# Rework of cross-engine handshakes in the pipelined DLRM tower: counting semaphores with starting credits, earlier one-hot id prefetch, and a later MLP slot in the block schedule

A Trainium2 kernel in raw Bass, reviewed for correctness before it was run.

## The reference

~~~python
import numpy as np
import jax
import jax.numpy as jnp
def _softmax(x, axis=-1):
    return jax.nn.softmax(x, axis=axis)
def _gelu(x):
    return jax.nn.gelu(x, approximate=True)
def _silu(x):
    return jax.nn.silu(x)
def _sigmoid(x):
    return jax.nn.sigmoid(x)
def _layernorm(x, axis=-1, eps=1e-05):
    m = jnp.mean(x, axis=axis, keepdims=True)
    v = jnp.var(x, axis=axis, keepdims=True)
    return (x - m) / jnp.sqrt(v + eps)
def _scatter_add(tgt, idx, src, axis=0):
    return tgt.at[idx].add(src)
def _segment_sum(src, seg, n):
    return jax.ops.segment_sum(src, seg, n)
kernel_name = 'mk_dlrm_tower_d1_rec_r8_2e50d0'
def setup_inputs(seed: int=0):
    np.random.seed(seed)
    _w = jnp.asarray
    def _rec_inputs():
        import jax
        import jax.numpy as jnp
        _tk = jax.random.key(seed)
        dense_ctx = jax.random.normal(jax.random.fold_in(_tk, 190), (2048, 16), jnp.float32)
        ids = jnp.stack([jax.random.randint(jax.random.fold_in(_tk, 200 + f), (2048,), 0, v, jnp.int32) for f, v in enumerate([1250, 12500, 1000, 1000, 1250, 1250, 1000, 1000, 1000, 125000, 12500, 12500, 1000, 12500, 1250, 12500, 1000, 1250, 1250, 1000, 12500, 1250, 1000, 12500, 1000, 12500, 1000])], axis=1)
        tbl_0 = 0.05 * jax.random.normal(jax.random.fold_in(_tk, 500 + 0), (1250, 128), jnp.float32)
        tbl_1 = 0.05 * jax.random.normal(jax.random.fold_in(_tk, 500 + 1), (12500, 128), jnp.float32)
        tbl_2 = 0.05 * jax.random.normal(jax.random.fold_in(_tk, 500 + 2), (1000, 128), jnp.float32)
        tbl_3 = 0.05 * jax.random.normal(jax.random.fold_in(_tk, 500 + 3), (1000, 128), jnp.float32)
        tbl_4 = 0.05 * jax.random.normal(jax.random.fold_in(_tk, 500 + 4), (1250, 128), jnp.float32)
        tbl_5 = 0.05 * jax.random.normal(jax.random.fold_in(_tk, 500 + 5), (1250, 128), jnp.float32)
        tbl_6 = 0.05 * jax.random.normal(jax.random.fold_in(_tk, 500 + 6), (1000, 128), jnp.float32)
        tbl_7 = 0.05 * jax.random.normal(jax.random.fold_in(_tk, 500 + 7), (1000, 128), jnp.float32)
        tbl_8 = 0.05 * jax.random.normal(jax.random.fold_in(_tk, 500 + 8), (1000, 128), jnp.float32)
        tbl_9 = 0.05 * jax.random.normal(jax.random.fold_in(_tk, 500 + 9), (125000, 128), jnp.float32)
        tbl_10 = 0.05 * jax.random.normal(jax.random.fold_in(_tk, 500 + 10), (12500, 128), jnp.float32)
        tbl_11 = 0.05 * jax.random.normal(jax.random.fold_in(_tk, 500 + 11), (12500, 128), jnp.float32)
        tbl_12 = 0.05 * jax.random.normal(jax.random.fold_in(_tk, 500 + 12), (1000, 128), jnp.float32)
        tbl_13 = 0.05 * jax.random.normal(jax.random.fold_in(_tk, 500 + 13), (12500, 128), jnp.float32)
        tbl_14 = 0.05 * jax.random.normal(jax.random.fold_in(_tk, 500 + 14), (1250, 128), jnp.float32)
        tbl_15 = 0.05 * jax.random.normal(jax.random.fold_in(_tk, 500 + 15), (12500, 128), jnp.float32)
        tbl_16 = 0.05 * jax.random.normal(jax.random.fold_in(_tk, 500 + 16), (1000, 128), jnp.float32)
        tbl_17 = 0.05 * jax.random.normal(jax.random.fold_in(_tk, 500 + 17), (1250, 128), jnp.float32)
        tbl_18 = 0.05 * jax.random.normal(jax.random.fold_in(_tk, 500 + 18), (1250, 128), jnp.float32)
        tbl_19 = 0.05 * jax.random.normal(jax.random.fold_in(_tk, 500 + 19), (1000, 128), jnp.float32)
        tbl_20 = 0.05 * jax.random.normal(jax.random.fold_in(_tk, 500 + 20), (12500, 128), jnp.float32)
        tbl_21 = 0.05 * jax.random.normal(jax.random.fold_in(_tk, 500 + 21), (1250, 128), jnp.float32)
        tbl_22 = 0.05 * jax.random.normal(jax.random.fold_in(_tk, 500 + 22), (1000, 128), jnp.float32)
        tbl_23 = 0.05 * jax.random.normal(jax.random.fold_in(_tk, 500 + 23), (12500, 128), jnp.float32)
        tbl_24 = 0.05 * jax.random.normal(jax.random.fold_in(_tk, 500 + 24), (1000, 128), jnp.float32)
        tbl_25 = 0.05 * jax.random.normal(jax.random.fold_in(_tk, 500 + 25), (12500, 128), jnp.float32)
        tbl_26 = 0.05 * jax.random.normal(jax.random.fold_in(_tk, 500 + 26), (1000, 128), jnp.float32)
        _rk = jax.random.fold_in(_tk, 7)
        W_top1 = 0.0521996 * jax.random.normal(jax.random.fold_in(_tk, 801), (367, 512), jnp.float32)
        W_top2 = 0.0441942 * jax.random.normal(jax.random.fold_in(_tk, 802), (512, 256), jnp.float32)
        W_top3 = 0.0625 * jax.random.normal(jax.random.fold_in(_tk, 803), (256, 1), jnp.float32)
        b_top1 = jnp.zeros((512,), jnp.float32)
        b_top2 = jnp.zeros((256,), jnp.float32)
        return (dense_ctx, ids, tbl_0, tbl_1, tbl_2, tbl_3, tbl_4, tbl_5, tbl_6, tbl_7, tbl_8, tbl_9, tbl_10, tbl_11, tbl_12, tbl_13, tbl_14, tbl_15, tbl_16, tbl_17, tbl_18, tbl_19, tbl_20, tbl_21, tbl_22, tbl_23, tbl_24, tbl_25, tbl_26, W_top1, b_top1, W_top2, b_top2, W_top3)
    dense_ctx, ids, tbl_0, tbl_1, tbl_2, tbl_3, tbl_4, tbl_5, tbl_6, tbl_7, tbl_8, tbl_9, tbl_10, tbl_11, tbl_12, tbl_13, tbl_14, tbl_15, tbl_16, tbl_17, tbl_18, tbl_19, tbl_20, tbl_21, tbl_22, tbl_23, tbl_24, tbl_25, tbl_26, W_top1, b_top1, W_top2, b_top2, W_top3 = _rec_inputs()
    def _L0_rec_setup():
        import jax, jax.numpy as jnp
        import numpy as np
        def _tri_indices(num_feas):
            return np.array([i * num_feas + j for j in range(1, num_feas) for i in range(j)], dtype=np.int32)
        key = jax.random.key(seed)
        batch, num_feas, embed_dim = (2048, 27, 128)
        inputs = jax.random.normal(key, (batch, num_feas, embed_dim), dtype=jnp.float32)
        return {'inputs': inputs, 'num_feas': num_feas}
    _L0_rec_all = _L0_rec_setup()
    _L0_rec_in = {k: v for k, v in _L0_rec_all.items() if k in ()}
    del _L0_rec_all
    return {'dense_ctx': dense_ctx, 'ids': ids, 'tbl_0': tbl_0, 'tbl_1': tbl_1, 'tbl_2': tbl_2, 'tbl_3': tbl_3, 'tbl_4': tbl_4, 'tbl_5': tbl_5, 'tbl_6': tbl_6, 'tbl_7': tbl_7, 'tbl_8': tbl_8, 'tbl_9': tbl_9, 'tbl_10': tbl_10, 'tbl_11': tbl_11, 'tbl_12': tbl_12, 'tbl_13': tbl_13, 'tbl_14': tbl_14, 'tbl_15': tbl_15, 'tbl_16': tbl_16, 'tbl_17': tbl_17, 'tbl_18': tbl_18, 'tbl_19': tbl_19, 'tbl_20': tbl_20, 'tbl_21': tbl_21, 'tbl_22': tbl_22, 'tbl_23': tbl_23, 'tbl_24': tbl_24, 'tbl_25': tbl_25, 'tbl_26': tbl_26, 'W_top1': W_top1, 'b_top1': b_top1, 'W_top2': W_top2, 'b_top2': b_top2, 'W_top3': W_top3}
def reference(dense_ctx, ids, tbl_0, tbl_1, tbl_2, tbl_3, tbl_4, tbl_5, tbl_6, tbl_7, tbl_8, tbl_9, tbl_10, tbl_11, tbl_12, tbl_13, tbl_14, tbl_15, tbl_16, tbl_17, tbl_18, tbl_19, tbl_20, tbl_21, tbl_22, tbl_23, tbl_24, tbl_25, tbl_26, W_top1, b_top1, W_top2, b_top2, W_top3):
    import jax
    import jax.numpy as jnp
    def _L0_rec_ref(inputs, num_feas):
        import jax, jax.numpy as jnp
        import numpy as np
        def _tri_indices(num_feas):
            return np.array([i * num_feas + j for j in range(1, num_feas) for i in range(j)], dtype=np.int32)
        dot = jnp.einsum('bnd,bmd->bnm', inputs, inputs)
        idx = jnp.asarray(_tri_indices(num_feas))
        flat = dot.reshape(inputs.shape[0], num_feas * num_feas)
        return flat[:, idx]
    e = jnp.stack([tbl_0[ids[:, 0]], tbl_1[ids[:, 1]], tbl_2[ids[:, 2]], tbl_3[ids[:, 3]], tbl_4[ids[:, 4]], tbl_5[ids[:, 5]], tbl_6[ids[:, 6]], tbl_7[ids[:, 7]], tbl_8[ids[:, 8]], tbl_9[ids[:, 9]], tbl_10[ids[:, 10]], tbl_11[ids[:, 11]], tbl_12[ids[:, 12]], tbl_13[ids[:, 13]], tbl_14[ids[:, 14]], tbl_15[ids[:, 15]], tbl_16[ids[:, 16]], tbl_17[ids[:, 17]], tbl_18[ids[:, 18]], tbl_19[ids[:, 19]], tbl_20[ids[:, 20]], tbl_21[ids[:, 21]], tbl_22[ids[:, 22]], tbl_23[ids[:, 23]], tbl_24[ids[:, 24]], tbl_25[ids[:, 25]], tbl_26[ids[:, 26]]], axis=1)
    z = _L0_rec_ref(e, 27)
    z = z.reshape(z.shape[0], -1)
    h = jnp.concatenate([z, dense_ctx], axis=1)
    h = jnp.maximum(h @ W_top1 + b_top1, 0.0)
    h = jnp.maximum(h @ W_top2 + b_top2, 0.0)
    y = h @ W_top3
    return y
_drawn_inputs = setup_inputs
def setup_inputs(seed=0):
    import zlib
    import numpy as np
    out = dict(_drawn_inputs(seed))
    spreads = {'b_top1': (0.0, 0.1), 'b_top2': (0.0, 0.1)}
    factors = {}
    for name, (base, spread) in spreads.items():
        noise = np.random.default_rng([zlib.crc32(name.encode()), seed]).standard_normal(out[name].shape)
        drawn = base * np.exp(spread * noise) if base else spread * noise
        out[name] = jnp.asarray(drawn.astype(out[name].dtype))
    for name, factor in factors.items():
        out[name] = (out[name] * factor).astype(out[name].dtype)
    return out
~~~

## The kernel before

This version passed the check below.

~~~python
import concourse.bass as bass
from concourse import mybir
from contextlib import ExitStack
P = 128
BATCH, D = 2048, 128
FEATURES = 27
DENSE = 16
SIZES = [1250, 12500, 1000, 1000, 1250, 1250, 1000, 1000, 1000, 125000, 12500, 12500, 1000, 12500, 1250,
         12500, 1000, 1250, 1250, 1000, 12500, 1250, 1000, 12500, 1000, 12500, 1000]
ONEHOT = [2, 3, 6, 7, 8, 12, 16, 19]
GATHERED = [f for f in range(FEATURES) if f not in ONEHOT]
SLOTS = GATHERED + ONEHOT
NG, NO = len(GATHERED), len(ONEHOT)
BLK = 256
BLOCKS = BATCH // BLK
TILES = BLK // P
QUAD = 4
NQ = BLK // QUAD
PAD = P // QUAD
VOCAB = 1000
CHUNKS = 8
VP = VOCAB // CHUNKS
HALF = CHUNKS // 2
GROUPS = [range(a, min(a + 4, NG)) for a in range(0, NG, 4)]
NGR = len(GROUPS)
PAIRS_OH = NO // 2
LEAD_UNITS = PAIRS_OH
BLOCK_UNITS = TILES * NGR + PAIRS_OH
QUADS_BANK = 4
UNIT_BANKS = 2
UNIT_Q = QUADS_BANK * UNIT_BANKS
UNITS = NQ // UNIT_Q
UNITS_TILE = UNITS // TILES
SQ = FEATURES * FEATURES
H1, H2 = 512, 256
M1, M2 = H1 // P, H2 // P
MLP_STEPS = M1 + M2 + 1
STRIDE = FEATURES + 1
KMAX = 13
I_CHUNKS = [(0, 9), (9, 18), (18, 26)]
DENSE_HALF = DENSE // 2
DENSE_AT = 9 * KMAX
FAR_AT = 8 * KMAX
K_ROWS = [DENSE_AT + DENSE_HALF, DENSE_AT + DENSE_HALF, FAR_AT + 13]
def onehot_unit(v):
    return NGR + v if v < 2 else 2 * NGR + v
def tile_unit(q, last):
    return q * (NGR + (0 if last else 2))
def build(nc, ids_gather, ids_onehot, dense, tables, w1, b1, w2, b2, w3, y):
    f32, f32r, i32 = mybir.dt.float32, mybir.dt.float32r, mybir.dt.int32
    ALU = mybir.AluOpType
    ACT = mybir.ActivationFunctionType
    dots_dram = nc.dram_tensor("dots_dram", (BLOCKS, SQ, QUAD, NQ), f32).ap()
    with ExitStack() as ctx:
        def sb(name, shape, dt):
            return ctx.enter_context(nc.sbuf_tensor(name, shape, dt))
        def pb(name, shape):
            return ctx.enter_context(nc.psum_tensor(name, shape, f32))
        def sem(name):
            return ctx.enter_context(nc.semaphore(name))
        tab_hi = sb("tab_hi", [P, NO, CHUNKS, D], f32r)
        tab_lo = sb("tab_lo", [P, NO, CHUNKS, D], f32r)
        emb = sb("emb", [P, 2, BLK, PAD], f32)
        rows = sb("rows", [P, TILES, NG, D], f32)
        idx = sb("idx", [P, 2 * TILES, NG], i32)
        idb = sb("idb", [P, 4, BLK], i32)
        mask = sb("mask", [P, 2, HALF, BLK], f32r)
        dots = sb("dots", [P, 2, FEATURES, NQ], f32)
        zT = sb("zT", [P, 2, 3, BLK], f32)
        w1_sb = sb("w1_sb", [P, 3, H1], f32)
        w2_sb = sb("w2_sb", [P, M1, H2], f32)
        w3_sb = sb("w3_sb", [P, M2], f32)
        b1_sb = sb("b1_sb", [P, M1], f32)
        b2_sb = sb("b2_sb", [P, M2], f32)
        h1 = sb("h1", [P, M1, BLK], f32)
        h2 = sb("h2", [P, M2, BLK], f32)
        y_sb = sb("y_sb", [1, 2, BLK], f32)
        ident = sb("ident", [P, P], f32)
        cmp_i = sb("cmp_i", [P, CHUNKS], i32)
        cmp = sb("cmp", [P, CHUNKS], f32)
        staged = emb[0:VP, 1, :, :].rearrange("p a s -> p (a s)").rearrange(
            "p (f n) -> p f n", f=NO)
        emb_ps = pb("emb_ps", [P, 2, 512])
        dots_ps = pb("dots_ps", [P, 2, UNIT_BANKS, 512])
        mlp_ps = pb("mlp_ps", [P, 2, 512])
        table_in = [sem(f"table_in{f}") for f in range(NO)]
        idx_in = [sem(f"idx_in{k}") for k in range(2 * TILES)]
        idb_in = [sem(f"idb_in{k}") for k in range(4)]
        weights_in = sem("weights_in")
        gathered = [[sem(f"gathered{q}_{g}") for g in range(NGR)] for q in range(TILES)]
        ident_zeroed = sem("ident_zeroed")
        ident_ready = sem("ident_ready")
        cmp_iota = sem("cmp_iota")
        cmp_ready = sem("cmp_ready")
        hi_ready = sem("hi_ready")
        lo_ready = sem("lo_ready")
        pads_zero = sem("pads_zero")
        mask_ready = sem("mask_ready")
        mask_used = sem("mask_used")
        tile_full = sem("tile_full")
        emb_ps_empty = sem("emb_ps_empty")
        dots_ps_full = sem("dots_ps_full")
        dots_ps_empty = sem("dots_ps_empty")
        mlp_ps_full = sem("mlp_ps_full")
        mlp_ps_empty = sem("mlp_ps_empty")
        dots_out = [sem(f"dots_out{k}") for k in range(2)]
        z_in = [sem(f"z_in{k}") for k in range(2)]
        y_out = [sem(f"y_out{k}") for k in range(2)]
        block = ctx.enter_context(nc.Block())
        def unit0(b):
            return LEAD_UNITS + BLOCK_UNITS * b
        def run_blocks(engine, step):
            step(0, 0, 0)
            with engine.Fori(0, BLOCKS // 2 - 1) as pair:
                step(2 * pair + 1, 1, pair)
                step(2 * pair + 2, 0, pair + 1)
            step(BLOCKS - 1, 1, BLOCKS // 2 - 1)
        def is_int(x, v):
            return isinstance(x, int) and x == v
        @block.sync
        def _(sp):
            def load_idx(b, parity, nth):
                for q in range(TILES):
                    k = parity * TILES + q
                    sp.dma_start(idx[:, k, :], ids_gather[:, bass.ds((b * TILES + q) * NG, NG)]
                                 ).then_inc(idx_in[k], 16)
            def load_idb(b, f):
                sp.dma_start(idb[:, f % 4, :],
                             ids_onehot[f:f + 1, bass.ds(b * BLK, BLK)].broadcast_to([P, BLK])
                             ).then_inc(idb_in[f % 4], 16)
            def store_y(b, parity):
                sp.wait_ge(mlp_ps_empty, MLP_STEPS * b + MLP_STEPS)
                sp.dma_start(y[0:1, bass.ds(b * BLK, BLK)], y_sb[0:1, parity, :]).then_inc(y_out[parity], 16)
            load_idx(0, 0, 0)
            for f in range(4):
                load_idb(0, f)
            for f in range(NO):
                for a, z in ((0, 112), (112, VP)):
                    sp.dma_start(staged[a:z, f, :],
                                 tables[ONEHOT[f]].rearrange("(p c) d -> p (c d)", c=CHUNKS)[a:z, :]
                                 ).then_inc(table_in[f], 16)
            row = 0
            for c in range(3):
                sp.dma_start(w1_sb[0:K_ROWS[c], c, :], w1[row:row + K_ROWS[c], :]).then_inc(weights_in, 16)
                row += K_ROWS[c]
            sp.dma_start(w2_sb[:, :, :], w2.rearrange("(m p) n -> p m n", p=P)).then_inc(weights_in, 16)
            sp.dma_start(w3_sb[:, :], w3).then_inc(weights_in, 16)
            sp.dma_start(b1_sb[:, :], b1).then_inc(weights_in, 16)
            sp.dma_start(b2_sb[:, :], b2).then_inc(weights_in, 16)
            for f in range(4, NO):
                sp.wait_ge(mask_ready, 2 * (f - 4) + 2)
                load_idb(0, f)
            def step(b, parity, nth):
                last = is_int(b, BLOCKS - 1)
                if not last:
                    if not is_int(b, 0):
                        sp.wait_ge(tile_full, TILES * NGR * b)
                    load_idx(b + 1, 1 - parity, nth)
                    for f in range(NO):
                        sp.wait_ge(mask_ready, 2 * (NO * (b + 1) + f - 4) + 2)
                        load_idb(b + 1, f)
                if not is_int(b, 0):
                    store_y(b - 1, 1 - parity)
                sp.wait_ge(dots_ps_empty, UNITS * b + UNITS)
                square = dots_dram[bass.ds(b, 1), :, :, :].rearrange(
                    "o (i j) s g -> (o i) j s g", j=FEATURES)
                for s in range(QUAD):
                    sp.dma_start(square[:, :, s, :], dots[PAD * s:PAD * s + FEATURES, parity, :, :]
                                 ).then_inc(dots_out[parity], 16)
                if not is_int(b, 0):
                    sp.wait_ge(mlp_ps_full, MLP_STEPS * (b - 1))
                sp.wait_ge(dots_out[parity], 16 * QUAD * (nth + 1))
                flat = dots_dram[bass.ds(b, 1), 0:STRIDE * 26, :, :].rearrange(
                    "o (i c) s g -> (o i) c (s g)", c=STRIDE)
                for c, (a, z) in enumerate(I_CHUNKS):
                    sp.dma_start(zT[0:(z - a) * KMAX, parity, c, :], flat[a:z, 1:KMAX + 1, :]
                                 ).then_inc(z_in[parity], 16)
                sp.dma_start(zT[FAR_AT:FAR_AT + 13, parity, 2, :], flat[0:13, KMAX + 1, :]
                             ).then_inc(z_in[parity], 16)
                for c in range(2):
                    sp.dma_start(zT[DENSE_AT:DENSE_AT + DENSE_HALF, parity, c, :],
                                 dense[c * DENSE_HALF:(c + 1) * DENSE_HALF, bass.ds(b * BLK, BLK)]
                                 ).then_inc(z_in[parity], 16)
            run_blocks(sp, step)
            store_y(BLOCKS - 1, 1)
            for k in range(2):
                sp.wait_ge(y_out[k], 16 * (BLOCKS // 2))
        @block.gpsimd
        def _(pool):
            nc.gpsimd.iota(cmp_i[:, :], pattern=[[1, CHUNKS]], base=0, channel_multiplier=CHUNKS
                           ).then_inc(cmp_iota, 1)
            nc.gpsimd.memset(ident[:, :], 0.0).then_inc(ident_zeroed, 1)
            pool.wait_ge(ident_zeroed, 1)
            nc.gpsimd.affine_select(out=ident[:, :], in_=ident[:, :], compare_op=ALU.not_equal, fill=1.0,
                                    base=0, pattern=[[-1, P]], channel_multiplier=1).then_inc(ident_ready, 1)
            groups_read = pool.alloc_register("groups_read")
            idx_count = [pool.alloc_register(f"idx_count{k}") for k in range(2)]
            for reg in [groups_read] + idx_count:
                pool.reg_mov(reg, 0)
            def step(b, parity, nth):
                pool.reg_add(idx_count[parity], idx_count[parity], 16)
                for q in range(TILES):
                    k = parity * TILES + q
                    for g, group in enumerate(GROUPS):
                        if not is_int(b, 0):
                            pool.reg_add(groups_read, groups_read, 1)
                        pool.wait_ge(ident_ready, 1)
                        if g == 0:
                            pool.wait_ge(idx_in[k], idx_count[parity])
                        if not is_int(b, 0):
                            pool.wait_ge(tile_full, groups_read)
                        for r in group:
                            nc.gpsimd.indirect_dma_start(
                                rows[:, q, r, :], None, tables[GATHERED[r]][:, :],
                                bass.IndirectOffsetOnAxis(idx[:, k, r:r + 1], 0)).then_inc(gathered[q][g], 16)
            run_blocks(pool, step)
        @block.scalar
        def _(act):
            for f in range(NO):
                act.wait_ge(table_in[f], 32)
                nc.scalar.copy(tab_hi[0:VP, f, :, :], staged[:, f, :].rearrange("p (c d) -> p c d", c=CHUNKS)
                               ).then_inc(hi_ready, 1)
            def empty_onehot(b, offset, v, parity):
                act.wait_ge(mask_used, 2 * (NO * b + 2 * v + 2))
                nc.scalar.copy(emb[:, parity, :, NG + 2 * v:NG + 2 * v + 2],
                               emb_ps[:, offset % 2, :].rearrange("p (k b) -> p b k", k=2)
                               ).then_inc(emb_ps_empty, 1)
            def empty_tile(b, parity, q, last):
                for g, group in enumerate(GROUPS):
                    offset = tile_unit(q, last) + g
                    act.wait_ge(tile_full, TILES * NGR * b + NGR * q + g + 1)
                    k = len(group)
                    nc.scalar.copy(emb[:, parity, q * P:(q + 1) * P, group[0]:group[0] + k],
                                   emb_ps[:, offset % 2, 0:k * P].rearrange("p (k b) -> p b k", k=k)
                                   ).then_inc(emb_ps_empty, 1)
            def relu(b, m):
                act.wait_ge(mlp_ps_full, MLP_STEPS * b + m // 2 * 2 + 2)
                if m < M1:
                    out, bias, at = h1[:, m, :], b1_sb[:, m:m + 1], m
                else:
                    out, bias, at = h2[:, m - M1, :], b2_sb[:, m - M1:m - M1 + 1], m - M1
                nc.scalar.activation(out, mlp_ps[:, at // 2, at % 2 * BLK:(at % 2 + 1) * BLK], ACT.Relu,
                                     bias=bias).then_inc(mlp_ps_empty, 1)
            def empty_y(b, parity):
                act.wait_ge(mlp_ps_full, MLP_STEPS * b + MLP_STEPS)
                nc.scalar.copy(y_sb[0:1, parity, :].rearrange("p (g s) -> p g s", s=QUAD),
                               mlp_ps[0:1, 1, 0:BLK].rearrange("p (s g) -> p g s", s=QUAD)
                               ).then_inc(mlp_ps_empty, 1)
            for v in range(PAIRS_OH):
                empty_onehot(0, v, v, 0)
            act.wait_ge(weights_in, 16 * 7)
            act.wait_ge(pads_zero, 1)
            def step(b, parity, nth):
                first, last = is_int(b, 0), is_int(b, BLOCKS - 1)
                empty_tile(b, parity, 0, last)
                if not last:
                    empty_onehot(b + 1, onehot_unit(0), 0, 1 - parity)
                if not first:
                    for m in range(M1 + M2):
                        relu(b - 1, m)
                if not last:
                    empty_onehot(b + 1, onehot_unit(1), 1, 1 - parity)
                if not first:
                    if parity == 1:
                        act.wait_ge(y_out[0], 16 * nth)
                    else:
                        act.wait_ge(y_out[1], 16 * (nth - 1))
                    empty_y(b - 1, 1 - parity)
                empty_tile(b, parity, 1, last)
                if not last:
                    for v in (2, 3):
                        empty_onehot(b + 1, onehot_unit(v), v, 1 - parity)
            run_blocks(act, step)
            for m in range(M1 + M2):
                relu(BLOCKS - 1, m)
            act.wait_ge(y_out[1], 16 * (BLOCKS // 2 - 1))
            empty_y(BLOCKS - 1, 1)
        @block.vector
        def _(dve):
            nc.vector.memset(emb[:, 0, :, FEATURES:PAD], 0.0)
            dve.wait_ge(cmp_iota, 1)
            nc.vector.tensor_copy(cmp[:, :], cmp_i[:, :]).then_inc(cmp_ready, 1)
            dve.wait_ge(cmp_ready, 1)
            def masks(b, f, ids_before):
                dve.wait_ge(idb_in[f % 4], 16 * (ids_before + 1))
                for h in range(2):
                    n = 2 * (NO * b + f) + h
                    if not (isinstance(n, int) and n < 2):
                        dve.wait_ge(mask_used, n - 1)
                    for c in range(HALF):
                        at = h * HALF + c
                        made = nc.vector.tensor_scalar(mask[0:VP, h, c, :], idb[0:VP, f % 4, :],
                                                       cmp[0:VP, at:at + 1], None, ALU.is_equal)
                    made.then_inc(mask_ready, 1)
            for f in range(NO):
                dve.wait_ge(hi_ready, f + 1)
                nc.vector.tensor_tensor(
                    tab_lo[0:VP, f, :, :].rearrange("p c d -> p (c d)"), staged[:, f, :],
                    tab_hi[0:VP, f, :, :].rearrange("p c d -> p (c d)").bitcast(f32),
                    ALU.subtract).then_inc(lo_ready, 1)
                masks(0, f, f // 4)
            dve.wait_ge(lo_ready, NO)
            nc.vector.memset(emb[:, 1, :, FEATURES:PAD], 0.0).then_inc(pads_zero, 1)
            def step(b, parity, nth):
                last = is_int(b, BLOCKS - 1)
                if not is_int(b, 0):
                    dve.wait_ge(dots_out[parity], 16 * QUAD * nth)
                for u in range(UNITS):
                    if not last:
                        masks(b + 1, u, (b + 1) * (NO // 4) + u // 4)
                    dve.wait_ge(dots_ps_full, UNITS * b + u + 1)
                    for s in range(QUAD):
                        a, z = PAD * s, PAD * s + FEATURES
                        src = dots_ps[a:z, u % 2, :, 0:QUADS_BANK * QUAD * FEATURES].rearrange(
                            "p a (c t j) -> p a c t j", c=QUADS_BANK, t=QUAD)[:, :, :, s, :]
                        dst = dots[a:z, parity, :, u * UNIT_Q:(u + 1) * UNIT_Q].rearrange(
                            "p j (a c) -> p a c j", a=UNIT_BANKS)
                        taken = nc.vector.tensor_copy(dst, src)
                    taken.then_inc(dots_ps_empty, 1)
            run_blocks(dve, step)
        @block.tensor
        def _(pe):
            def onehot(b, f, n, offset):
                if f % 2 == 0 and not (isinstance(n, int) and n < 2):
                    pe.wait_ge(emb_ps_empty, n - 1)
                out = emb_ps[:, offset % 2, f % 2 * BLK:(f % 2 + 1) * BLK]
                for h in range(2):
                    pe.wait_ge(mask_ready, 2 * (NO * b + f) + h + 1)
                    for c in range(HALF):
                        at = h * HALF + c
                        nc.tensor.matmul(out, tab_hi[0:VP, f, at, :], mask[0:VP, h, c, :],
                                         start=(at == 0), stop=False)
                        done = nc.tensor.matmul(out, tab_lo[0:VP, f, at, :], mask[0:VP, h, c, :],
                                                start=False, stop=(at == CHUNKS - 1))
                    done.then_inc(mask_used, 1)
            def tile(b, q, nth, last):
                for g, group in enumerate(GROUPS):
                    offset = tile_unit(q, last) + g
                    pe.wait_ge(emb_ps_empty, unit0(b) + offset - 1)
                    pe.wait_ge(gathered[q][g], 16 * len(group) * (b + 1))
                    for i, r in enumerate(group):
                        done = nc.tensor.transpose(emb_ps[:, offset % 2, i * P:(i + 1) * P], rows[:, q, r, :],
                                                   ident[:, :])
                    done.then_inc(tile_full, 1)
            def dot_unit(b, parity, u):
                n = UNITS * b + u
                if not (isinstance(n, int) and n < 2):
                    pe.wait_ge(dots_ps_empty, n - 1)
                for i in range(UNIT_Q):
                    at = (u * UNIT_Q + i) * QUAD
                    col = i % QUADS_BANK * QUAD * FEATURES
                    done = nc.tensor.matmul(
                        dots_ps[:, u % 2, i // QUADS_BANK, col:col + QUAD * FEATURES].rearrange(
                            "p (t j) -> p t j", t=QUAD),
                        emb[:, parity, at:at + QUAD, :], emb[:, parity, at:at + QUAD, 0:FEATURES],
                        start=True, stop=True)
                done.then_inc(dots_ps_full, 1)
            def layer1(b, parity, nth):
                pe.wait_ge(z_in[parity], 16 * 6 * (nth + 1))
                pe.wait_ge(mlp_ps_empty, MLP_STEPS * b)
                for m in range(M1):
                    for c in range(3):
                        done = nc.tensor.matmul(mlp_ps[:, m // 2, m % 2 * BLK:(m % 2 + 1) * BLK],
                                                w1_sb[0:K_ROWS[c], c, m * P:(m + 1) * P],
                                                zT[0:K_ROWS[c], parity, c, :], start=(c == 0), stop=(c == 2))
                    done.then_inc(mlp_ps_full, 1)
            def layer2(b):
                pe.wait_ge(mlp_ps_empty, MLP_STEPS * b + M1)
                for m in range(M2):
                    for c in range(M1):
                        done = nc.tensor.matmul(mlp_ps[:, 0, m * BLK:(m + 1) * BLK],
                                                w2_sb[:, c, m * P:(m + 1) * P], h1[:, c, :],
                                                start=(c == 0), stop=(c == M1 - 1))
                    done.then_inc(mlp_ps_full, 1)
            def layer3(b):
                pe.wait_ge(mlp_ps_empty, MLP_STEPS * b + M1 + M2)
                for c in range(M2):
                    done = nc.tensor.matmul(mlp_ps[0:1, 1, 0:BLK], w3_sb[:, c:c + 1], h2[:, c, :],
                                            start=(c == 0), stop=(c == M2 - 1))
                done.then_inc(mlp_ps_full, 1)
            for f in range(NO):
                pe.wait_ge(lo_ready, f + 1)
                onehot(0, f, f // 2, f // 2)
            pe.wait_ge(ident_ready, 1)
            pe.wait_ge(weights_in, 16 * 7)
            pe.wait_ge(pads_zero, 1)
            def step(b, parity, nth):
                first, last = is_int(b, 0), is_int(b, BLOCKS - 1)
                for q in range(TILES):
                    tile(b, q, nth, last)
                    pe.wait_ge(emb_ps_empty, unit0(b) + tile_unit(q, last) + NGR)
                    for i in range(UNITS_TILE):
                        u = q * UNITS_TILE + i
                        dot_unit(b, parity, u)
                        if not last:
                            v = u // 2
                            onehot(b + 1, u, unit0(b) + onehot_unit(v), onehot_unit(v))
                        if not first and q == 0:
                            if i == 1:
                                layer1(b - 1, 1 - parity, nth - (1 if parity == 0 else 0))
                            if i == 2:
                                layer2(b - 1)
                            if i == 3:
                                layer3(b - 1)
            run_blocks(pe, step)
            layer1(BLOCKS - 1, 1, BLOCKS // 2 - 1)
            layer2(BLOCKS - 1)
            layer3(BLOCKS - 1)
def pair_column(a, c):
    i, j = min(a, c), max(a, c)
    return j * (j - 1) // 2 + i
def layer1_rows():
    pairs = FEATURES * (FEATURES - 1) // 2
    def pair(row):
        return pair_column(SLOTS[row // FEATURES], SLOTS[row % FEATURES])
    order = []
    for c, (a, z) in enumerate(I_CHUNKS):
        order += [pair(STRIDE * i + k) for i in range(a, z) for k in range(1, KMAX + 1)]
        if c < 2:
            order += [pairs + c * DENSE_HALF + i for i in range(DENSE_HALF)]
    order += [pair(STRIDE * i + KMAX + 1) for i in range(13)]
    return order
def kernel(**inputs):
    import numpy as _np
    import concourse.bacc as _bacc
    from concourse import mybir as _mybir
    from concourse.bass_utils import run_bass_kernel_spmd as _run
    nc = _bacc.Bacc("TRN2", target_bir_lowering=False, num_devices=1)
    ids = _np.asarray(inputs["ids"])
    arrays = {
        "ids_gather": ids.reshape(BATCH // P, P, FEATURES)[:, :, GATHERED].transpose(1, 0, 2).reshape(P, -1),
        "ids_onehot": ids[:, ONEHOT].T,
        "dense": _np.asarray(inputs["dense_ctx"]).reshape(BLOCKS, NQ, QUAD, DENSE).transpose(
            3, 0, 2, 1).reshape(DENSE, BATCH),
        "w1": _np.asarray(inputs["W_top1"])[layer1_rows(), :],
        "b1": _np.asarray(inputs["b_top1"]).reshape(M1, P).T,
        "w2": _np.asarray(inputs["W_top2"]),
        "b2": _np.asarray(inputs["b_top2"]).reshape(M2, P).T,
        "w3": _np.asarray(inputs["W_top3"]).reshape(M2, P).T,
    }
    for f in range(FEATURES):
        arrays[f"tbl_{f}"] = _np.asarray(inputs[f"tbl_{f}"])
    arrays = {k: _np.ascontiguousarray(v) for k, v in arrays.items()}
    aps = {k: nc.dram_tensor(k, v.shape, _mybir.dt.from_np(v.dtype), kind="ExternalInput").ap()
           for k, v in arrays.items()}
    y = nc.dram_tensor("y", (1, BATCH), _mybir.dt.float32, kind="ExternalOutput").ap()
    build(nc, aps["ids_gather"], aps["ids_onehot"], aps["dense"], [aps[f"tbl_{f}"] for f in range(FEATURES)],
          aps["w1"], aps["b1"], aps["w2"], aps["b2"], aps["w3"], y)
    r = _run(nc, [arrays], core_ids=[0])
    return r.results[0]["y"].reshape(BATCH, 1)
~~~

## The change

The change loosens the block pipeline. The one-hot ids of the next block's first four features are loaded one step earlier, with a padded extra id block so the last loop trip needs no special case. The MLP of the previous block moves to dot units 3, 4 and 5 on the PE, and ScalarE's evacuations are reordered to match. Buffer reuse of `dots`, `y_sb` and the MLP PSUM is governed by counters that start with credits, so every loop trip uses one linear threshold.

~~~diff
--- before.py
+++ after.py
@@ -104,8 +104,11 @@
         mlp_ps_full = sem("mlp_ps_full")
         mlp_ps_empty = sem("mlp_ps_empty")
         dots_out = [sem(f"dots_out{k}") for k in range(2)]
         z_in = [sem(f"z_in{k}") for k in range(2)]
+        MLP_CREDIT, DOTS_CREDIT, Y_CREDIT = MLP_STEPS, 1, 2
+        dots_stored = sem("dots_stored")
+        y_stored = sem("y_stored")
         y_out = [sem(f"y_out{k}") for k in range(2)]
         block = ctx.enter_context(nc.Block())
         def unit0(b):
             return LEAD_UNITS + BLOCK_UNITS * b
@@ -118,8 +121,10 @@
         def is_int(x, v):
             return isinstance(x, int) and x == v
         @block.sync
         def _(sp):
+            sp.sem_inc(dots_stored, DOTS_CREDIT)
+            sp.sem_inc(y_stored, Y_CREDIT)
             def load_idx(b, parity, nth):
                 for q in range(TILES):
                     k = parity * TILES + q
                     sp.dma_start(idx[:, k, :], ids_gather[:, bass.ds((b * TILES + q) * NG, NG)]
@@ -128,9 +133,9 @@
                 sp.dma_start(idb[:, f % 4, :],
                              ids_onehot[f:f + 1, bass.ds(b * BLK, BLK)].broadcast_to([P, BLK])
                              ).then_inc(idb_in[f % 4], 16)
             def store_y(b, parity):
-                sp.wait_ge(mlp_ps_empty, MLP_STEPS * b + MLP_STEPS)
+                sp.wait_ge(mlp_ps_empty, MLP_CREDIT + MLP_STEPS * (b + 1))
                 sp.dma_start(y[0:1, bass.ds(b * BLK, BLK)], y_sb[0:1, parity, :]).then_inc(y_out[parity], 16)
             load_idx(0, 0, 0)
             for f in range(4):
                 load_idb(0, f)
@@ -146,20 +151,20 @@
             sp.dma_start(w2_sb[:, :, :], w2.rearrange("(m p) n -> p m n", p=P)).then_inc(weights_in, 16)
             sp.dma_start(w3_sb[:, :], w3).then_inc(weights_in, 16)
             sp.dma_start(b1_sb[:, :], b1).then_inc(weights_in, 16)
             sp.dma_start(b2_sb[:, :], b2).then_inc(weights_in, 16)
-            for f in range(4, NO):
+            for f in range(4, NO + 4):
                 sp.wait_ge(mask_ready, 2 * (f - 4) + 2)
-                load_idb(0, f)
+                load_idb(f // NO, f % NO)
             def step(b, parity, nth):
                 last = is_int(b, BLOCKS - 1)
                 if not last:
                     if not is_int(b, 0):
                         sp.wait_ge(tile_full, TILES * NGR * b)
                     load_idx(b + 1, 1 - parity, nth)
-                    for f in range(NO):
+                    for f in range(4, NO + 4):
                         sp.wait_ge(mask_ready, 2 * (NO * (b + 1) + f - 4) + 2)
-                        load_idb(b + 1, f)
+                        load_idb(b + 1 + f // NO, f % NO)
                 if not is_int(b, 0):
                     store_y(b - 1, 1 - parity)
                 sp.wait_ge(dots_ps_empty, UNITS * b + UNITS)
                 square = dots_dram[bass.ds(b, 1), :, :, :].rearrange(
@@ -167,10 +172,14 @@
                 for s in range(QUAD):
                     sp.dma_start(square[:, :, s, :], dots[PAD * s:PAD * s + FEATURES, parity, :, :]
                                  ).then_inc(dots_out[parity], 16)
                 if not is_int(b, 0):
-                    sp.wait_ge(mlp_ps_full, MLP_STEPS * (b - 1))
+                    sp.wait_ge(mlp_ps_empty, MLP_STEPS * b)
                 sp.wait_ge(dots_out[parity], 16 * QUAD * (nth + 1))
+                sp.sem_inc(dots_stored, 1)
+                if not is_int(b, 0):
+                    sp.wait_ge(y_out[1 - parity], 16 * (nth + (1 if parity == 1 else 0)))
+                    sp.sem_inc(y_stored, 1)
                 flat = dots_dram[bass.ds(b, 1), 0:STRIDE * 26, :, :].rearrange(
                     "o (i c) s g -> (o i) c (s g)", c=STRIDE)
                 for c, (a, z) in enumerate(I_CHUNKS):
                     sp.dma_start(zT[0:(z - a) * KMAX, parity, c, :], flat[a:z, 1:KMAX + 1, :]
@@ -184,8 +193,10 @@
             run_blocks(sp, step)
             store_y(BLOCKS - 1, 1)
             for k in range(2):
                 sp.wait_ge(y_out[k], 16 * (BLOCKS // 2))
+            for k in range(4):
+                sp.wait_ge(idb_in[k], 16 * (2 * BLOCKS + 1))
         @block.gpsimd
         def _(pool):
             nc.gpsimd.iota(cmp_i[:, :], pattern=[[1, CHUNKS]], base=0, channel_multiplier=CHUNKS
                            ).then_inc(cmp_iota, 1)
@@ -215,8 +226,9 @@
                                 bass.IndirectOffsetOnAxis(idx[:, k, r:r + 1], 0)).then_inc(gathered[q][g], 16)
             run_blocks(pool, step)
         @block.scalar
         def _(act):
+            act.sem_inc(mlp_ps_empty, MLP_CREDIT)
             for f in range(NO):
                 act.wait_ge(table_in[f], 32)
                 nc.scalar.copy(tab_hi[0:VP, f, :, :], staged[:, f, :].rearrange("p (c d) -> p c d", c=CHUNKS)
                                ).then_inc(hi_ready, 1)
@@ -254,27 +266,28 @@
                 first, last = is_int(b, 0), is_int(b, BLOCKS - 1)
                 empty_tile(b, parity, 0, last)
                 if not last:
                     empty_onehot(b + 1, onehot_unit(0), 0, 1 - parity)
-                if not first:
-                    for m in range(M1 + M2):
-                        relu(b - 1, m)
                 if not last:
                     empty_onehot(b + 1, onehot_unit(1), 1, 1 - parity)
                 if not first:
-                    if parity == 1:
-                        act.wait_ge(y_out[0], 16 * nth)
-                    else:
-                        act.wait_ge(y_out[1], 16 * (nth - 1))
+                    for m in range(M1):
+                        relu(b - 1, m)
+                empty_tile(b, parity, 1, last)
+                if not first:
+                    for m in range(M1, M1 + M2):
+                        relu(b - 1, m)
+                if not last:
+                    empty_onehot(b + 1, onehot_unit(2), 2, 1 - parity)
+                if not first:
+                    act.wait_ge(y_stored, b)
                     empty_y(b - 1, 1 - parity)
-                empty_tile(b, parity, 1, last)
                 if not last:
-                    for v in (2, 3):
-                        empty_onehot(b + 1, onehot_unit(v), v, 1 - parity)
+                    empty_onehot(b + 1, onehot_unit(3), 3, 1 - parity)
             run_blocks(act, step)
             for m in range(M1 + M2):
                 relu(BLOCKS - 1, m)
-            act.wait_ge(y_out[1], 16 * (BLOCKS // 2 - 1))
+            act.wait_ge(y_stored, BLOCKS)
             empty_y(BLOCKS - 1, 1)
         @block.vector
         def _(dve):
             nc.vector.memset(emb[:, 0, :, FEATURES:PAD], 0.0)
@@ -303,9 +316,9 @@
             nc.vector.memset(emb[:, 1, :, FEATURES:PAD], 0.0).then_inc(pads_zero, 1)
             def step(b, parity, nth):
                 last = is_int(b, BLOCKS - 1)
                 if not is_int(b, 0):
-                    dve.wait_ge(dots_out[parity], 16 * QUAD * nth)
+                    dve.wait_ge(dots_stored, b)
                 for u in range(UNITS):
                     if not last:
                         masks(b + 1, u, (b + 1) * (NO // 4) + u // 4)
                     dve.wait_ge(dots_ps_full, UNITS * b + u + 1)
@@ -356,25 +369,25 @@
                         start=True, stop=True)
                 done.then_inc(dots_ps_full, 1)
             def layer1(b, parity, nth):
                 pe.wait_ge(z_in[parity], 16 * 6 * (nth + 1))
-                pe.wait_ge(mlp_ps_empty, MLP_STEPS * b)
+                pe.wait_ge(mlp_ps_empty, MLP_CREDIT + MLP_STEPS * b)
                 for m in range(M1):
                     for c in range(3):
                         done = nc.tensor.matmul(mlp_ps[:, m // 2, m % 2 * BLK:(m % 2 + 1) * BLK],
                                                 w1_sb[0:K_ROWS[c], c, m * P:(m + 1) * P],
                                                 zT[0:K_ROWS[c], parity, c, :], start=(c == 0), stop=(c == 2))
                     done.then_inc(mlp_ps_full, 1)
             def layer2(b):
-                pe.wait_ge(mlp_ps_empty, MLP_STEPS * b + M1)
+                pe.wait_ge(mlp_ps_empty, MLP_CREDIT + MLP_STEPS * b + M1)
                 for m in range(M2):
                     for c in range(M1):
                         done = nc.tensor.matmul(mlp_ps[:, 0, m * BLK:(m + 1) * BLK],
                                                 w2_sb[:, c, m * P:(m + 1) * P], h1[:, c, :],
                                                 start=(c == 0), stop=(c == M1 - 1))
                     done.then_inc(mlp_ps_full, 1)
             def layer3(b):
-                pe.wait_ge(mlp_ps_empty, MLP_STEPS * b + M1 + M2)
+                pe.wait_ge(mlp_ps_empty, MLP_CREDIT + MLP_STEPS * b + M1 + M2)
                 for c in range(M2):
                     done = nc.tensor.matmul(mlp_ps[0:1, 1, 0:BLK], w3_sb[:, c:c + 1], h2[:, c, :],
                                             start=(c == 0), stop=(c == M2 - 1))
                 done.then_inc(mlp_ps_full, 1)
@@ -394,14 +407,14 @@
                         dot_unit(b, parity, u)
                         if not last:
                             v = u // 2
                             onehot(b + 1, u, unit0(b) + onehot_unit(v), onehot_unit(v))
-                        if not first and q == 0:
-                            if i == 1:
+                        if not first:
+                            if u == 3:
                                 layer1(b - 1, 1 - parity, nth - (1 if parity == 0 else 0))
-                            if i == 2:
+                            if u == 4:
                                 layer2(b - 1)
-                            if i == 3:
+                            if u == 5:
                                 layer3(b - 1)
             run_blocks(pe, step)
             layer1(BLOCKS - 1, 1, BLOCKS // 2 - 1)
             layer2(BLOCKS - 1)
@@ -428,9 +441,9 @@
     nc = _bacc.Bacc("TRN2", target_bir_lowering=False, num_devices=1)
     ids = _np.asarray(inputs["ids"])
     arrays = {
         "ids_gather": ids.reshape(BATCH // P, P, FEATURES)[:, :, GATHERED].transpose(1, 0, 2).reshape(P, -1),
-        "ids_onehot": ids[:, ONEHOT].T,
+        "ids_onehot": _np.concatenate([ids[:, ONEHOT].T, ids[:BLK, ONEHOT].T], axis=1),
         "dense": _np.asarray(inputs["dense_ctx"]).reshape(BLOCKS, NQ, QUAD, DENSE).transpose(
             3, 0, 2, 1).reshape(DENSE, BATCH),
         "w1": _np.asarray(inputs["W_top1"])[layer1_rows(), :],
         "b1": _np.asarray(inputs["b_top1"]).reshape(M1, P).T,
~~~

## The check

The check is the build for the chip, then a run in the instruction-level simulator with its race detector on. The run must end, and the outputs must be finite and agree with the reference within bounds. The ways it can end:

A. it passes
B. a data race: two accesses to the same memory (SBUF, PSUM or DRAM) that nothing orders, a PSUM bank conflict among them
C. a semaphore race: a wait that different increments can meet, or an increment or clear that is not ordered with a wait and can change what the wait sees
D. deadlock or hang: instructions wait on each other for ever, whether the build finds the cycle, the simulator stops, or the run times out
E. NaN or inf turns up in an output or on the way
F. wrong values: finite, but they differ from the reference by more than the check allows
G. a read of memory that was never written or still holds another tile's data, or an access out of bounds
H. the build refuses the kernel: no space, an operand or instruction that the hardware rules do not allow, or a check of the builder such as low-precision accumulation
I. the chip stops the program with an error

## The review, before the run

Constants: 8 blocks, `NGR`=5, `BLOCK_UNITS`=14, `UNITS`=8, `MLP_STEPS`=7. `nth` equals b//2 in every call from `run_blocks`.

**`dots` reuse.** SP starts `dots_stored` at 1 and adds 1 after `sp.wait_ge(dots_out[parity], 16 * QUAD * (nth + 1))`, so it reads b+2 after step b. DVE step b rewrites the buffer of block b-2 and waits for b, which SP reaches in step b-2. The wait on all four DMAs comes before the increment, so the ordering carries through SP. Safe.

**`y_sb` reuse.** SP adds to `y_stored` from b=1, giving 2+b after step b. The wait on `y_out[1 - parity]` is 16*(nth+1) for odd b and 16*nth for even b, exactly the stores issued so far. `empty_y(b-1)` must follow the store of y(b-3), complete at SP step b-2, where the counter is b. The tail waits for 8, reached at step 6 after y(5). Safe.

**`mlp_ps_empty` with a credit of 7.** Every PE wait and `store_y` add `MLP_CREDIT`. The one without it, `sp.wait_ge(mlp_ps_empty, MLP_STEPS * b)`, equals 7 + 7(b-1). That means blocks 0..b-2 are finished, so `layer1(b-2)` has finished reading `zT[parity]`. `store_y(b-1)` already waited for more. `relu` and `empty_y` wait on `mlp_ps_full`, which has no credit and was not shifted. Safe.

**`idb` slots.** Loading (b+1, 4+u) waits for mask (b+1, u). Loading (b+2, u) waits for 2*(8(b+1)+4+u)+2, which is mask (b+1, 4+u), the last reader of that slot. At most one DMA per slot is in flight. Loads per slot: 3 in the prologue plus 2 in each of 7 steps, 17 in all, matching `16 * (2 * BLOCKS + 1)`. DVE's waits 16*(2(b+1)+u//4+1) match load order: mask (1,0) needs 48, the third load. The furthest slice is block 8, columns 2048..2303, inside the padded `ids_onehot`.

**Deadlock, PE against ACT.** ACT retires units 0–4, 5, 6, then relu 0–3, units 7–11, relu 4–5, unit 12, y, unit 13.
- PE runs `layer1` at u=3 after `onehot` 3, so units 5 and 6 can be emptied before ACT blocks on relu.
- `tile(b,1)` group 2 needs unit 7 emptied. ACT reaches it after the relus, whose `layer1` is already issued.
- `layer2` at u=4 follows `tile(b, 1)` and `onehot` 4, which need only units through 11 emptied.
- `layer3` needs relu 4–5, which ACT runs before unit 12. Unit 12 needs `onehot` 5, which PE issues before `layer3`.
- `empty_y` waits on `layer3` of block b-1 and, of SP, on step b-2 only.
- In the last block the tile offsets are 0–9 and the same argument holds.

**Deadlock, SP.** Step b now waits for mask (b+1, 7) before `store_y(b-1)`. That mask needs PE through u=6, `zT` of b-1 from SP step b-1, and credits from step b-2. Nothing in that chain needs SP later in step b. The prologue waits through mask (0,7), which needs only loads already issued.

**PSUM banks and operands.** Relu 0–1 reads bank 0 while `layer1` writes bank 1. `layer2` waits for four relus, `layer3` for six. `emb_ps` still alternates banks, with ACT emptying units in the same numeric order. `h1` and `h2` are rewritten only after PE has passed the older readers. `emb[:, 1 - parity]` is written only after `mask_used` from PE work that follows the dots of b-1.

**Numerics and layout.** No arithmetic changes. The extra id block is loaded but never compared.

**Least trust.** The bare `sem_inc` credits and increments deserve it. The Trainium skill's PSUM page warns that a sequencer increment does not prove earlier engine work complete. Here each SP increment inside `step` follows an explicit wait on the DMA semaphore, and the starting credits of SP and ACT claim no work, so the warning does not apply. What remains is whether the builder and detector accept those increments beside completion increments.

A 0.85, B 0.03, C 0.04, D 0.03, E 0.005, F 0.015, G 0.01, H 0.015, I 0.005

Forecast: A

## The result

The version passed the check.

## An earlier try

An earlier version of this change failed with a semaphore race:

~~~text
SemaphoreRace: The program ends on core 0 but no engine of the core is ordered after these semaphore increments. Wait for each on core 0 before the program ends (a plain Pool drain also waits for Pool's own DMAs):
  semaphore $112 idb_in0: SP (I-412) (incremented it to 272)
  semaphore $113 idb_in1: SP (I-424) (incremented it to 272)
  semaphore $114 idb_in2: SP (I-436) (incremented it to 272)
  semaphore $115 idb_in3: SP (I-448) (incremented it to 272)
~~~

From that version to this one:

~~~diff
--- before.py
+++ after.py
@@ -194,6 +194,8 @@
             store_y(BLOCKS - 1, 1)
             for k in range(2):
                 sp.wait_ge(y_out[k], 16 * (BLOCKS // 2))
+            for k in range(4):
+                sp.wait_ge(idb_in[k], 16 * (2 * BLOCKS + 1))
         @block.gpsimd
         def _(pool):
             nc.gpsimd.iota(cmp_i[:, :], pattern=[[1, CHUNKS]], base=0, channel_multiplier=CHUNKS
~~~

## Which parts matter

Each of these was run through the same check:

- the change without its part at lines 171 to 219 (from `sp.wait_ge(mlp_ps_full, MLP_STEPS * (b - 1))`) of the kernel before: deadlocked ("DeadlockException: Deadlock detected! / simulate(): machine quiescent with 46 timeline(s) still parked — deadlock: /   core 0 I-1223: parked on SemWait { wait: SyncWait { sync_type: semaphore, id: 140, ant_name: Some("mlp_ps_full"), wait_mode: sem_ge_reg, wait_value: None, wait_reg: Some("Activation_tmp_1220") }, receive_overhead_ns: 8 }")
- the change without its part at lines 258 to 276 (from `if not first:`) of the kernel before: deadlocked ("DeadlockException: Deadlock detected! / simulate(): machine quiescent with 11 timeline(s) still parked — deadlock: /   core 0 I-1244: parked on SemWait { wait: SyncWait { sync_type: semaphore, id: 140, ant_name: Some("mlp_ps_full"), wait_mode: sem_ge_reg, wait_value: None, wait_reg: Some("Activation_tmp_1241") }, receive_overhead_ns: 8 }")
- the change without its part at lines 307 to 368 (from `dve.wait_ge(dots_out[parity], 16 * QUAD * nth)`) of the kernel before: failed with a data race ("PsumBankConflict: PSUM bank conflict (core 0): Activation READ(mlp_ps) and the earlier PE WRITE(mlp_ps) both use PSUM bank 6, partitions 0-31, and nothing orders them: the earlier instruction is PE instruction #2009 and engine Activation is only synchronized with PE instructions through #2000. Two engines may not access one 2048-byte PSUM bank within the same 32-partition quadrant at the same time, reads included and whether or not their bytes overlap (here partitions 0-127 on PE and 0-127 on Activation): the bank is one single-ported RAM per partition a")

## Why

Three partial versions and the earlier try decide most of this.

**MLP credit.** `act.sem_inc(mlp_ps_empty, MLP_CREDIT)` raises `mlp_ps_empty` by 7, and the PE waits and `store_y` add the same 7. With the part at lines 171 to 219 left out, the increment goes and the PE waits stay. `layer1` of block 0 then waits for 7 before it adds anything to `mlp_ps_full`. In its step 1 ACT reaches `relu(0, 0)`, which waits for `mlp_ps_full` at 2, before it has added anything to `mlp_ps_empty`. Each waits for the other. The printed deadlock shows an Activation wait on `mlp_ps_full`, which fits. That part also holds the `dots_stored` and `y_stored` increments, so the run does not test those separately.

**ACT order against PE order.** The PE issues `layer1` at `u == 3`, then `tile(b, 1)`, then `layer2` at `u == 4`. The old ACT order ran all six relus before emptying one-hot pair 1, which is unit 6 of the block.

Take b=1, where `unit0(1)` is 18. Group 1 of `tile(1, 1)` has offset 8 and waits for `emb_ps_empty` at 25. ACT has emptied units 0 to 5 by then, so the count is 24. ACT stands at `relu(0, 4)`, which waits for `mlp_ps_full` at 6. Only the 4 increments of `layer1` exist, because `layer2` comes later in PE order. The run without lines 258 to 276 stopped with Activation on `mlp_ps_full`. The new order empties pair 1 first, and runs relus 4 and 5 only after `empty_tile(b, parity, 1, last)`.

**Waits that must carry the credit.** Lines 307 to 368 cover the DVE wait and the PE waits of `layer1` and `layer2`. With the old forms, `layer2`'s `MLP_STEPS * b + M1` asks for 4 real increments of `mlp_ps_empty` beyond the blocks before, but the 7 credited ones already supply them. The wait no longer holds `layer2` behind relus 0 to 3. Both `layer1` (m = 0, 1) and `layer2` write `mlp_ps[:, 0]`, which is bank 6 after two banks of `emb_ps` and four of `dots_ps`.

The numbers place the reported conflict. Count PE matmuls and transposes from 1:
- prologue 128, step 0 230, steps 1 to 6 252 each, step 7 124, giving 1994;
- the tail `layer1` takes 1995 to 2006, and its m = 1 group ends at #2000;
- the tail `layer2` starts at 2007, so #2009 is one of its writes.

`relu` for m = 0 and 1 waits only for that m = 1 group, which matches "through #2000". That the tool counts this way is inferred from the exact match.

In steps 1 to 7, `tile(b, 1)` group 2 needs unit 7 emptied (unit 5 in the last step), and ACT does that after relus 0 to 3. That incidentally orders `layer2` even with a weak wait. In the tail nothing but `mlp_ps_empty` does.

**End of program.** Each `idb` slot gets 3 + 2·7 = 17 loads, so 272. The last DVE wait on a slot is for 16 loads, 256. The padded block's loads have no other reader, and the earlier try failed on exactly 272 for all four slots. `sp.wait_ge(idb_in[k], 16 * (2 * BLOCKS + 1))` closes it.

**`dots` and `y_sb`.** Apart from the starting credits, SP increments `dots_stored` and `y_stored` only after `sp.wait_ge(dots_out[parity], ...)` and `sp.wait_ge(y_out[1 - parity], ...)`. By count, the consumers' thresholds `b` fall two steps back, the last use of the same parity.

The evidence does not settle whether these two counters, or the changed `layer1` wait, were needed. By reading, `layer1(b)` is already behind `store_y(b - 1)` through `z_in`. Not run separately.

## On a chip

No chip run is shown. The credits assume that every semaphore starts at zero, and no line of the kernel clears one; the Trainium skill's page on DMA states that rule for a DMA semaphore's first use. The bank order rests on semaphore counts in the code and not on simulated timing, so nothing shown gives a reason for it to differ on a chip.

## The review in hindsight

The forecast was right. Two steps decided it. One was the listing of ACT's order, "units 0–4, 5, 6, then relu 0–3, units 7–11, relu 4–5, unit 12, y, unit 13", set against the PE's waits; the run with the old ACT order deadlocked on that point. The other was the check that every PE wait and `store_y` "add `MLP_CREDIT`", which the bank conflict in the run without lines 307 to 368 bears out.

Two points were left unsaid, though neither step was wrong. The review says "`layer2` waits for four relus", but does not separate the loop, where `emb_ps` also orders the two, from the tail, where this wait alone does. It also notes that 17 loads are "matching `16 * (2 * BLOCKS + 1)`" without saying why that wait is required. DVE's own waits stop at 256, so the seventeenth load of each slot would end unobserved, and the earlier try failed there.

Its place of least trust, whether bare increments beside completion increments would be accepted, turned out harmless.

## What to carry to other kernels

When a counting semaphore is given a starting credit, list every wait on it and recompute each threshold, since a wait left unshifted, as `sp.wait_ge(mlp_ps_empty, MLP_STEPS * b)` is here on purpose, asks for one credit less of real work: a missing credit deadlocked here, and waits without the credit became a PSUM bank conflict. When work moves to another point of one engine's program, replay the partner engine's order with actual counts. Check the epilogue apart from the loop, because an ordering that other waits supply in the loop may be absent there. A prefetch past the last trip can leave completion increments that some engine must still wait for before the program ends (a plain Pool drain also waits for Pool's own DMAs).
